# A change to a kernel

A Trainium2 kernel in raw Bass. Each change is traced through the code before it is run; then its result is given, and at the end why.

## The inputs

From the reference program:

~~~python
kernel_name = 'mk_decoder_preln_d1_seqx_r2_3ebc81'
~~~

The reference program's inputs, by name, type and shape:

~~~text
x: float32 [4, 2048, 512]
ctx_1024: float32 [4, 77, 512]
L0_attn_log_dt: float32 [64]
L0_attn_log_Lambda_real: float32 [64]
L0_attn_Lambda_imag: float32 [64]
L0_attn_V: complex64 [64, 64]
L0_attn_Vinv: complex64 [64, 64]
L0_xattn_Wq: float32 [512, 512]
L0_xattn_Wk: float32 [512, 512]
L0_xattn_Wv: float32 [512, 512]
L0_xattn_Wo: float32 [512, 512]
L0_ffn_W_exp: float32 [512, 2048]
L0_ffn_b_exp: float32 [2048]
L0_ffn_up_weights: float32 [11, 1024, 2, 2]
L0_ffn_up_bias: float32 [2048]
L0_ffn_down_weights: float32 [11, 1024, 2, 2]
L0_ffn_W_con: float32 [2048, 512]
L0_ffn_b_con: float32 [512]
L0_ffn_down_bias: float32 [512]
~~~

## The kernel

This version passes the check below. Parts that the changes do not touch are left out, as marked.

~~~python
import concourse.bass as bass
from concourse import mybir
from contextlib import ExitStack
import math
def decoder_layer(nc, x, ctxT, log_dt, log_re, lam_im, vt, vinv, wqT, wkT, wvT, woT, wexpT, bexp, upbias,
                  lo_up, lo_dn, hi_up, hi_dn, wcon, bcon, dbias, ident_in, out):
    F32, F32R, I32 = mybir.dt.float32, mybir.dt.float32r, mybir.dt.int32
    ALU = mybir.AluOpType
    ACT = mybir.ActivationFunctionType
    AX = mybir.AxisListType
    P = 128
    NB, S, D = x.shape
    HS = vt.shape[0]
    L = ctxT.shape[2] // x.shape[0]
    HID = wexpT.shape[0]
    NH = 16
    HD = D // NH
    KC = D // P
    HPC = P // HD
    CK = HPC * L
    LP = L + L % 2
# ... lines 22 to 25 left out
    VW = [2 * HD, HPC * HD, HPC * HD]
    V_AT = [0, VW[0], VW[0] + VW[1], sum(VW)]
    assert 2 * L <= P + L and 2 * P < CK <= 2 * P + KB
    MC = HID // P
    LOS = 7
    HIS = 4
    LOW = lo_up.shape[1]
    GT = 512
    LG = P // MC
    XS = 5
    STAGES = 8
    T = GT // P
    NG = NB * S // GT
# ... lines 39 to 49 left out
    x1_d = nc.dram_tensor("x1_scratch", [NB * S, D], F32).ap()
    x2_d = nc.dram_tensor("x2_scratch", [NB * S, D], F32).ap()
    x1_st = x1_d.rearrange("(t g p) d -> g p t d", t=NB, p=P)
    x1_ld = x1_d.rearrange("(g t p) d -> g p t d", t=T, p=P)
# ... lines 54 to 63 stand in the diff
    WB, RING, GR = 2, 7, 4
    wup_d = nc.dram_tensor("wup_scratch", [P, UNITS, 2, HW], F32).ap()
    wdn_d = nc.dram_tensor("wdn_scratch", [P, UNITS, 2, HW], F32).ap()
    raw = lambda a: a.bitcast(F32)
    rows = lambda w: w.rearrange("(k p) n -> p k n", p=P)
    base = -(-nc.sbuf_base // 64) * 64
    class Region:
        def __init__(self, at):
            self.at = at
        def put(self, name, shape, dt):
            size = 4 * math.prod(shape[1:])
            t = nc.alloc_sbuf_tensor_at(name, shape, dt, offset=self.at)
            self.at += -(-size // 32) * 32
            return t
    keep = Region(base)
    ident = keep.put("ident", [P, P], F32)
    up_b = keep.put("up_b", [P, MC], F32)
# ... lines 81 to 93 left out
    after_keep = keep.at
    r1 = Region(after_keep)
    xa = r1.put("xa", [P, XS, T, D], F32)
# ... lines 97 to 103 stand in the diff
    xt1l = r1.put("xt1l", [P, 2, KC, GT], F32R)
    rh = r1.put("rh", [P, NB * HS], F32R)
    rl = r1.put("rl", [P, NB * HS], F32R)
    wb_at = r1.at
    xg = r1.put("xg", [P, MC, D], F32)
    yd = nc.alloc_sbuf_tensor_at("yd", [P, MC, D], F32, offset=wb_at)
    wgd_at = r1.at
    wgd = r1.put("wgd", [P, LOW], F32)
# ... lines 112 to 114 left out
    while len(stage_at) < STAGES:
        stage_at.append(r1.at)
        r1.at += 4 * D
# ... lines 118 to 129 stand in the diff
    ktl = rs.put("ktl", [P, KC, NB * L], F32R)
    assert rs.at <= after_keep + 4 * 3 * T * D
# ... lines 132 to 143 stand in the diff
    vi_s = rt.put("vi_s", [HS, HS, 2], F32)
    vr, vi, avr, avi, avn, t0, t1 = (rt.put(n, [HS, HS], F32) for n in ("vr", "vi", "avr", "avi", "avn", "t0", "t1"))
    ur2, ui2, un2 = (rt.put(n, [HS, 2, HS], F32) for n in ("ur2", "ui2", "un2"))
# ... lines 147 to 163 stand in the diff
    wqh = r2.put("wqh", [P, KC, D], F32R)
    wq_raw = nc.alloc_sbuf_tensor_at("wq_raw", [P, KC, D], F32, offset=r2.at)
# ... lines 166 to 199 left out
    X = r3.put("X", [P, 2 * T, D], F32)
    rawx = r3.put("rawx", [P, 4, 2, GT], F32)
    spots = []
    for at, end in ((after_keep, after_keep + 4 * T * D), (r3.at, es_end)):
# ... lines 204 to 212 left out
    U = nc.alloc_sbuf_tensor_at("U", [P, 4, GT], F32, offset=after_keep + 4 * T * D)
    before = spots[-1] + 8 * GT
# ... lines 215 to 221 left out
    for at, end in ((r3.at, nc.sbuf_usable_end), (before, ring_at), (after_keep + 8 * T * D, free_first)):
        at = -(-at // 32) * 32
# ... lines 224 to 227 left out
    for at in spots[2 * PROD:]:
        places += [at, at + 4 * GT]
    assert len(places) >= 4 * HC
    G = [[nc.alloc_sbuf_tensor_at(f"G{q}_{c}", [P, GT], F32, offset=places[4 * c + q]) for c in range(HC)] for q in range(4)]
    ob2 = nc.alloc_sbuf_tensor_at("ob2", [P, D], F32, offset=places[4 * HC - 1])
    lo_at = [MC * (2 ** (s + 1) - 2) for s in range(LOS + 1)]
    tup = wgu[:, lo_at[LOS - 1]:lo_at[LOS]]
    tdn = wgd[:, lo_at[LOS - 1]:lo_at[LOS]]
    with ExitStack() as ctx:
        def sem(name):
            return ctx.enter_context(nc.semaphore(name))
        ps = ctx.enter_context(nc.psum_tensor("ps", [P, 8, 512], F32))
        s5_loaded, ident_loaded, kctx_loaded, wv_loaded = (
            sem(n) for n in ("s5_loaded", "ident_loaded", "kctx_loaded", "wv_loaded"))
        lo_loaded = [sem("lo_up_loaded"), sem("lo_dn_loaded")]
# ... lines 243 to 249 stand in the diff
        kt_stored, v_stored = sem("kt_stored"), sem("v_stored")
        lo_step, tup_ready, tdn_ready = sem("lo_step"), sem("tup_ready"), sem("tdn_ready")
        bits_step, sel_step, path_ready, mq_ready = sem("bits_step"), sem("sel_step"), sem("path_ready"), sem("mq_ready")
        piece_pe, piece_act = sem("piece_pe"), sem("piece_act")
        stage_out = [sem(f"stage_out{i}") for i in range(STAGES)]
# ... lines 255 to 289 left out
        SLOTS, HI_SLOTS = 28, 24
# ... lines 291 to 297 left out
        UP_BANK = {A11: 0, S2: 1, S3: 2, A12: 0, S1: 3, A22: 2, S4: 3}
        DN_BANK = {A11: 0, S2: 2, S3: 4, A12: 0, S1: 2, A22: 4, S4: 2}
# ... lines 300 to 317 left out
        def after(eng, s, n):
            if not (isinstance(n, int) and n == 0):
                eng.wait_ge(s, n)
        class Link:
            def __init__(self, eng, s, n=0):
                self.eng, self.s, self.n = eng, s, n
            def __call__(self, ins, meanwhile=None):
                self.n = self.n + 1
                ins.then_inc(self.s, 1)
                if meanwhile:
                    meanwhile()
                self.eng.wait_ge(self.s, self.n)
        class Slots:
# ... lines 331 to 334 left out
            def done(self, ins, n):
                ins.then_inc(self.s, n - self.last)
# ... lines 337 to 349 left out
        assert [(h, c) for h, _, _, c, _ in pieces] == [(0, 0), (1, 0), (1, 1), (2, 1), (3, 1), (3, 2), (3, 2)]
        def split3(pe, bank, parts, first=True, last=True, go_on=False):
            n = 3 * len(parts)
            i = 0
            for ah, al, bh, bl in parts:
                for a, b in ((ah, bh), (ah, bl), (al, bh)):
# ... lines 356 to 367 stand in the diff
        def pieces_at(g, c):
            first, m = group_end(g) - PER_GROUP[g], PER_GROUP[g]
            return range(first + (m * c + 3) // KC, first + (m * c + m + 3) // KC)
# ... lines 371 to 374 left out
        def _(sp):
            for k, v in enumerate((log_dt, log_re, lam_im)):
                sp.dma_start(sm[:, k:k + 1], v).then_inc(s5_loaded, 16)
            sp.dma_start(vt_s[:, :, :], vt).then_inc(s5_loaded, 16)
            sp.dma_start(vi_s[:, :, :], vinv).then_inc(s5_loaded, 16)
# ... lines 380 to 389 stand in the diff
            load_x(0)
            wexp_v = wexpT.rearrange("(c p) n -> p c n", p=P)
            for q in range(4):
                sp.dma_start(xu[:, 4 * q:4 * q + 4, :], wexp_v[:, 4 * q:4 * q + 4, :]).then_inc(xu_loaded[q], 16)
                if q == 0:
                    load_x(1)
            sp.dma_start(be[:, :], bexp).then_inc(bias_loaded, 16)
            sp.dma_start(ubg[:, :], upbias.rearrange("(l j) c -> c l j", j=MC), allow_slow_non_contiguous=True).then_inc(bias_loaded, 16)
            sp.wait_ge(kv_lo, KC)
# ... lines 399 to 413 stand in the diff
            def load_v(b):
# ... lines 415 to 421 stand in the diff
                sp.wait_ge(x1_loaded, g * 16)
# ... lines 423 to 450 stand in the diff
                        if g and g + 4 < NG:
                            load_x(g + 4)
                        n = g - (NG - 3)
# ... lines 454 to 469 stand in the diff
            sp.wait_ge(v_zero, 1)
            load_v(0)
            sp.dma_start(wo_raw[:, :, :], rows(woT)).then_inc(wo_loaded, 16)
# ... lines 473 to 480 left out
            def turn(g):
                sp.wait_ge(x1_loaded, g * 16 + 32)
# ... lines 483 to 490 stand in the diff
                for to, m in ((first, c), (second, c + HC)):
                    sp.dma_start(to, d[m].rearrange("p (a n) -> p a n", a=2)).then_inc(wc_loaded, 16)
            def store_wc(n):
                sp.wait_ge(wc_lo, 2 * n + 2)
                if n < HC:
                    to = wup_d[:, PROD * n:PROD * (n + 1)]
                else:
                    to = wdn_d.rearrange("p (j k) h n -> p j k h n", k=HC)[:, :, n - HC]
                sp.dma_start(to[:, :, 0], raw(wc_h[:, :, :])).then_inc(wc_stored, 16)
                sp.dma_start(to[:, :, 1], wc_s[:, :, :]).then_inc(wc_stored, 16)
# ... lines 501 to 564 left out
        @block.gpsimd
        def _(pool):
# ... lines 567 to 575 stand in the diff
                        new = new.rearrange("p (c o l) -> p c o l", o=2, l=n)
                        old = old.rearrange("p (c l) -> p c l", l=n).unsqueeze(2).broadcast_to([P, MC, 2, n])
                    else:
                        new = new.rearrange("p (h o) -> p h o", o=2)
                        old = old.unsqueeze(2).broadcast_to([P, MC * n, 2])
                    ins = nc.gpsimd.tensor_tensor(new, new, old, ALU.mult)
                    if s < LOS - 1:
                        link(ins)
                    else:
                        ins.then_inc(ready, 1)
            low_paths(wgu, True, lo_loaded[0], tup_ready)
            nc.gpsimd.memset(mhalf[:, :], -0.5).then_inc(half_ready, 1)
            def rsqrt(n, read, count):
# ... lines 589 to 592 left out
                pool.wait_ge(ln_pow, n + 1)
                nc.gpsimd.tensor_tensor(nmr[:, :], nmean[:, :], rstd[:, :], ALU.mult).then_inc(ln_ready, 1)
# ... lines 595 to 615 stand in the diff
                        nc.gpsimd.memset(kh[:, b].bitcast(F32), 0.0)
                        nc.gpsimd.memset(kl[:, b].bitcast(F32), 0.0).then_inc(k_zero, 1)
            pool.wait_ge(s5_done, KC * NG)
            nc.gpsimd.memset(vh[:, :, :].bitcast(F32), 0.0)
            nc.gpsimd.memset(vl[:, :, :].bitcast(F32), 0.0)
            for e in es:
# ... lines 622 to 635 stand in the diff
                    e = es[t % 2][:, :, 0:CK].rearrange("p f (h k) -> p f h k", k=L)
                    r = rinv[:, t % 2, :].rearrange("p (f h) -> p f h", f=KC)
                    for f in range(KC):
                        mul = nc.gpsimd.tensor_tensor(e[:, f], e[:, f], r[:, f].unsqueeze(2).broadcast_to([P, HPC, L]), ALU.mult)
# ... lines 640 to 677 left out
        def _(act):
# ... lines 679 to 685 left out
            def apply(xs, xn, ready):
                for t in range(T):
                    ins = apply_tile(xs, xn, t)
                ins.then_inc(ready, 1)
# ... lines 690 to 696 left out
            def hi1_piece(g, c):
                act.wait_ge(t1_done, KC * g + c + 1)
                A(xt1h[:, g % 2, c, :], ps[:, c, :], ACT.Copy).then_inc(hi1_done, 1)
# ... lines 700 to 702 left out
            for f in range(KC):
                act.wait_ge(kv_pe, f + 1)
                A(kth[:, f, :], ps[:, 4 + f, 0:NB * L], ACT.Copy).then_inc(kv_hi, 1)
            act.wait_ge(r_zero, 1)
            for k in range(NB):
# ... lines 708 to 710 left out
                for h in range(min(2, NB - k)):
                    half = slice(h * HS, (h + 1) * HS)
                    hi = A(rh[half, (k + h) * HS:(k + h + 1) * HS], ps[half, k, 0:HS], ACT.Copy, scale=2.0)
# ... lines 714 to 732 stand in the diff
                apply(x1[:, g % 4], xn2, xn2_ready)
            def hi_pre(out, n):
# ... lines 735 to 741 stand in the diff
                        if g + 1 < NG:
# ... lines 743 to 745 left out
                    if g == NG - 2 and c == 1:
                        act.wait_ge(wq_loaded, 16)
                        act.wait_ge(x1_stored, 16 * (NG - 4))
                        A(wqh[:, :, :], wq_raw[:, :, :], ACT.Copy, scale=SCALE).then_inc(wq_hi, 1)
# ... lines 750 to 781 left out
            def attn_act(g, has):
# ... lines 783 to 802 left out
                def exp(t):
                    if has(0):
# ... lines 805 to 813 left out
                        A(e, e, ACT.Exp).then_inc(exp_done, 1)
# ... lines 815 to 833 left out
                if g == NG:
# ... lines 835 to 837 left out
                    act.wait_ge(wc_stored, 32 * NG)
# ... lines 839 to 846 stand in the diff
                exp(2)
# ... lines 848 to 852 left out
                if isinstance(g, int) and g == 0:
                    act.wait_ge(wo_loaded, 16)
                    A(woh[:, :, :], wo_raw[:, :, :], ACT.Copy).then_inc(wo_hi, 1)
            attn_loop(act, attn_act)
            def gelu(p, c, q, i, chunk, src=None):
# ... lines 858 to 860 left out
                A(dst, dst if src is None else src, ACT.Gelu, bias=up_b[:, chunk:chunk + 1]).then_inc(gelu_done, 1)
# ... lines 862 to 915 left out
        def _(dve):
# ... lines 917 to 964 left out
            def moments(n, others=(None,) * 4):
# ... lines 966 to 976 left out
                V.tensor_scalar(var_e[:, :], sq[:, :], 1.0 / D, EPS, ALU.mult, ALU.add).then_inc(ln_var, 1)
# ... lines 978 to 983 left out
            picks = Link(dve, sel_step)
            def bit_masks():
                dve.wait_ge(ident_loaded, 16)
                V.tensor_reduce(same[:, :], ident[:, :].rearrange("p (c l) -> p l c", l=LG), AX.X, ALU.add)
                for b in range(HIS):
                    cols = ident[:, :].rearrange("p (a v r) -> p v a r", v=2, r=LG << b)
                    for v in range(2):
                        ins = V.tensor_reduce(bits[:, b, v:v + 1], cols[:, v], AX.XY, ALU.add)
                ins.then_inc(bits_step, 1)
# ... lines 993 to 1046 stand in the diff
                dve.wait_ge(s5_pe, k + 1)
# ... lines 1048 to 1063 stand in the diff
                    half = slice(h * HS, (h + 1) * HS)
                    cols = slice((k + h) * HS, (k + h + 1) * HS)
                    lo = V.scalar_tensor_tensor(rl[half, cols], ps[half, k, 0:HS], 2.0,
                                                rh[half, cols].bitcast(F32), ALU.mult, ALU.subtract)
                lo.then_inc(r_lo, 1)
            def lo1_piece(g, c):
                dve.wait_ge(hi1_done, KC * g + c + 1)
                sub(xt1l[:, g % 2, c, :], ps[:, c, :], xt1h[:, g % 2, c, :]).then_inc(lo1_done, 1)
# ... lines 1072 to 1076 left out
            def spread2(g, tiles):
# ... lines 1078 to 1080 left out
                if tiles[-1] == T - 1:
                    ins.then_inc(ln_step, 1)
            def moments2(g):
                moments(NG + g)
            def lo_pre(out, hi, n):
                dve.wait_ge(pre_hi, n + 1)
                sub(out, ps[:, n % KC, :], hi).then_inc(pre_lo, 1)
# ... lines 1088 to 1155 left out
            def attn_dve(g, has):
# ... lines 1157 to 1228 left out
                lo_v(3)
                if g == NG:
# ... lines 1231 to 1238 stand in the diff
                lo_x(2)
                residual(0, -1)
# ... lines 1241 to 1266 left out
            add = lambda o, a, b: V.tensor_tensor(o, a, b, ALU.add)
# ... lines 1268 to 1381 left out
        def _(pe):
# ... lines 1383 to 1386 left out
            for f in range(KC):
                for k in range(KC):
                    mm = pe.matmul(ps[:, 4 + f, 0:NB * L], wk[:, k, f * P:(f + 1) * P], cT[:, k, :], start=(k == 0), stop=(k == KC - 1))
                mm.then_inc(kv_pe, 1)
            flat = lambda w: w[:, :, :].rearrange("q a p -> q (a p)")
            pe.wait_ge(s5_dve, 2)
            U = (flat(ur2), flat(ui2), flat(un2))
            pe.wait_ge(wv_loaded, 16)
            for k in range(NB):
                if k == 0:
                    two(ps[:, 0, 0:HS], U[0], vr[:, :], U[2], vi[:, :])
                    two(ps[0:HS, 0, 128:256], vr[:, :], U[0], vi[:, :], U[2])
                    mm = two(ps[0:HS, 0, 256:384], vr[:, :], U[1], vi[:, :], U[0])
                else:
                    pe.wait_ge(s5_dve, 3 + k)
                    wr, wi = wr2[k - 1][:, :], wi2[k - 1][:, :]
                    mm = two(ps[:, k, 0:HS], wr, avr[:, :], wi, avn[:, :])
                    if k < NB - 1:
# ... lines 1405 to 1413 stand in the diff
                    pe.wait_ge(xn1_ready, T * g + 2 * h + 2)
                    for b in range(2 * KC):
# ... lines 1416 to 1418 left out
                        mm = pe.transpose(ps[:, c, at:at + P], xn1[:, (h * 2 * KC + b) * P:(h * 2 * KC + b + 1) * P], ident[:, :])
                        if h == 1 and b % 2 == 1:
                            mm.then_inc(t1_done, 1)
            def out1(g, c):
# ... lines 1423 to 1425 left out
                for b in range(2):
                    for h in range(2):
# ... lines 1428 to 1430 left out
                        mm = split3(pe, ps[:, 4 + n % 2, out_at - w:out_at],
                                    [(xt1h[:, g % 2, c, sl], xt1l[:, g % 2, c, sl], rh[:, 0:w], rl[:, 0:w])],
                                    first=(h == 0), last=(h == 1))
                mm.then_inc(s5_done, 1)
            def piece(n):
                after(pe, piece_act, max(n - 1, 0))
                bank = ps[:, 6 + n % 2, :]
                if n < BL:
                    c = n - LU
                    if c == 0:
                        pe.wait_ge(tup_ready, 1)
# ... lines 1442 to 1477 stand in the diff
                for t in range(T):
                    mm = pe.transpose(bank[:, t * P:(t + 1) * P], xn2[:, t, c * P:(c + 1) * P], ident[:, :])
                return mm
            def query(bank, o):
                cols = slice(o * P, (o + 1) * P)
                return split3(pe, bank, [(wqh[:, k, cols], wql[:, k, cols], xt2h[:, k, :], xt2l[:, k, :]) for k in range(KC)])
# ... lines 1484 to 1490 stand in the diff
                else:
                    pe.wait_ge(xn2_ready, 1)
# ... lines 1493 to 1506 left out
            pe.wait_ge(piece_act, PIECES)
            def turn3(p, i, bank):
# ... lines 1509 to 1512 left out
                mm.then_inc(x3_pe, 1)
# ... lines 1514 to 1722 left out
    by_chunk = lambda v: f(v.reshape(hid // 128, 128).T)
# ... lines 1724 to 1757 left out
~~~

## The check

Each version is built for the chip and then run in the instruction-level simulator with its race detector on. The run must end, and the outputs must be finite and agree with the reference within bounds. A version can fail by a data race, a semaphore race, a deadlock, NaN or inf, wrong values, a read of memory that it has not written, or a refusal by the build. The simulator fills memory that was never written with NaN and refuses most reads of bytes that still belong to an earlier tile. The race detector takes semaphore waits and drains, with what follows from them, as order. Queue order serves between TensorE's matmuls and transposes, except in the row-tile case below; on another engine it does not order a compute instruction's write after an earlier compute instruction's read, whatever the distance. It also counts as data races, when nothing orders them, two engines on one PSUM bank and 32-partition quadrant, reads included; two matmuls from different row tiles of one tiling mode into one bank and quadrant; and two Pool instructions in which different Q7 cores both read or both write the same 16 partitions, the cores being counted from each operand's start partition. A wait on an engine's compute instruction covers its earlier compute instructions. Most reads of SBUF or PSUM bytes last written under another tensor's name are refused, padding included.

## Change 1, to the kernel above

~~~diff
--- before.py
+++ after.py
@@ -54,10 +54,14 @@
     x2_g = x2_d.rearrange("(g t p) d -> g p t d", t=T, p=P)
     out_g = out.rearrange("b s d -> (b s) d").rearrange("(g t p) d -> g p t d", t=T, p=P)
     kt_d = nc.dram_tensor("kt_scratch", [2, P, KC, NB * L], F32).ap()
-    v_d = nc.dram_tensor("v_scratch", [2, L, NB, D], F32).ap()
+    VT = -(-NB * L // P)
+    v_rows = [min(P, NB * L - P * i) for i in range(VT)]
+    v_d = nc.dram_tensor("v_scratch", [2, NB * L, D], F32).ap()
+    wl_d = nc.dram_tensor("wlow_scratch", [HID, D], F32).ap()
+    wh_d = nc.dram_tensor("whigh_scratch", [HID, D], F32).ap()
     wu_d = nc.dram_tensor("wu_scratch", [MC, P, D], F32).ap()
     wd_d = nc.dram_tensor("wd_scratch", [MC, P, D], F32).ap()
-    b_d = nc.dram_tensor("b_scratch", [P, MC], F32).ap()
+    b_d = [nc.dram_tensor(n, [4, D], F32).ap() for n in ("blow_scratch", "bhigh_scratch")]
     PROD, HC, HW = 7, MC // 2, D // 2
     UNITS = HC * PROD
     NP = NG // 2
@@ -97,7 +101,9 @@
     wa_at = r1.at
     xu = r1.put("xu", [P, MC, D], F32)
     yg = nc.alloc_sbuf_tensor_at("yg", [P, MC, D], F32, offset=wa_at)
-    mq = [r1.put(n, [P, MC, P], F32) for n in ("mq_up", "mq_dn")]
+    mq = [r1.put("mq_up", [P, MC, P], F32)]
+    mq_dn_at = r1.at
+    mq.append(r1.put("mq_dn", [P, MC, P], F32))
     xn1 = r1.put("xn1", [P, T * D], F32)
     xt1_at = r1.at
     xt1h = r1.put("xt1h", [P, 2, KC, GT], F32R)
@@ -118,12 +124,16 @@
     stage = [nc.alloc_sbuf_tensor_at(f"stage{i}", [P, D], F32, offset=at) for i, at in enumerate(stage_at)]
     paths = [r1.put(n, [P, MC, MC], F32) for n in ("path_up", "path_dn")]
     be = r1.put("be", [P, MC], F32)
-    blo = r1.put("blo", [P, MC], F32)
+    ubs = r1.put("ubs", [P, MC], F32)
     bg = r1.put("bg", [P, MC], F32)
     ubg = r1.put("ubg", [P, MC], F32)
     bits = r1.put("bits", [P, HIS, 2], F32)
     same = r1.put("same", [P, LG], F32)
-    assert r1.at <= nc.sbuf_usable_end
+    sel, tree = [], []
+    for m, n in enumerate(("up", "dn")):
+        sel.append([r1.put(f"sel_{n}{b}", [P, MC, 1 << (b if m == 0 else HIS - 1 - b), 2], F32) for b in range(HIS)])
+        tree.append([r1.put(f"tree_{n}{i}", [P, MC, 4 << i], F32) for i in range(2)])
+    assert r1.at <= nc.sbuf_usable_end, (r1.at, nc.sbuf_usable_end)
     rs = Region(after_keep + 4 * T * D)
     cT = rs.put("cT", [P, KC, NB * L], F32)
     kth = rs.put("kth", [P, KC, NB * L], F32R)
@@ -132,12 +142,14 @@
     rs = Region(wb_at)
     wk = rs.put("wk", [P, KC, D], F32)
     wv = rs.put("wv", [P, KC, D], F32)
-    vsh = rs.put("vsh", [L, NB, D], F32R)
-    vsl = rs.put("vsl", [L, NB, D], F32R)
+    vsh = rs.put("vsh", [P, VT, D], F32R)
+    vsl = rs.put("vsl", [P, VT, D], F32R)
     assert rs.at <= wgd_at
     half_at = lambda t, i: xt1_at + 4 * KC * GT * (2 * t + i)
-    hw_at = [half_at(0, 1), after_keep]
-    hw = [nc.alloc_sbuf_tensor_at(n, [P, MC, HIS, MC // 2, 2, 2], F32, offset=at) for n, at in zip(("hw_up", "hw_dn"), hw_at)]
+    hw_up = nc.alloc_sbuf_tensor_at("hw_up", [P, MC, HIS, MC // 2, 2, 2], F32, offset=half_at(0, 1))
+    hw_dn = nc.alloc_sbuf_tensor_at("hw_dn", [P, MC, HIS, MC // 2, 2, 2], F32, offset=mq_dn_at)
+    rest = [hw_up] + [nc.alloc_sbuf_tensor_at(f"rest{i}", [P, MC, HIS, MC // 4 >> i, 2, 2], F32, offset=half_at(i % 2, 0))
+                      for i in range(HIS - 1)]
     rt = Region(half_at(1, 1))
     sm = rt.put("sm", [HS, 32], F32)
     vt_s = rt.put("vt_s", [HS, HS, 2], F32)
@@ -147,17 +159,6 @@
     wr2 = [rt.put(f"wr2_{k}", [HS, 2 * HS], F32) for k in range(NB - 1)]
     wi2 = [rt.put(f"wi2_{k}", [HS, 2 * HS], F32) for k in range(NB - 1)]
     assert rt.at <= half_at(1, 1) + 4 * KC * GT
-    sel, rest, tree = [], [], []
-    for m, n in enumerate(("up", "dn")):
-        rt = Region(half_at(m, 0))
-        other = rt.at
-        rt.at += 4 * MC * HIS * MC
-        sel.append([rt.put(f"sel_{n}{b}", [P, MC, 1 << (b if m == 0 else HIS - 1 - b), 2], F32) for b in range(HIS)])
-        rest.append([hw[m]] + [nc.alloc_sbuf_tensor_at(f"rest_{n}{i}", [P, MC, HIS, MC // 4 >> i, 2, 2], F32,
-                                                       offset=hw_at[m] if i % 2 else other)
-                               for i in range(HIS - 1)])
-        tree.append([rt.put(f"tree_{n}{i}", [P, MC, 4 << i], F32) for i in range(2)])
-        assert rt.at <= half_at(m, 0) + 4 * KC * GT
     r2 = Region(after_keep)
     x1 = r2.put("x1", [P, 4, T, D], F32)
     free_first = r2.at
@@ -243,7 +244,9 @@
         xu_loaded = [sem(f"xu_loaded{q}") for q in range(4)]
         bias_loaded, yg_loaded = sem("bias_loaded"), sem("yg_loaded")
         hw_loaded = [sem("hw_up_loaded"), sem("hw_dn_loaded")]
-        blo_stored, bg_loaded = sem("blo_stored"), sem("bg_loaded")
+        bg_loaded, ubs_loaded, upb_ready, pool_sel = sem("bg_loaded"), sem("ubs_loaded"), sem("upb_ready"), sem("pool_sel")
+        xg_loaded = [sem(f"xg_loaded{q}") for q in range(4)]
+        yd_loaded = [sem(f"yd_loaded{q}") for q in range(4)]
         s5_act, s5_dve, s5_pe = sem("s5_act"), sem("s5_dve"), sem("s5_pe")
         r_zero, r_hi, r_lo = sem("r_zero"), sem("r_hi"), sem("r_lo")
         kv_pe, kv_hi, kv_lo = sem("kv_pe"), sem("kv_hi"), sem("kv_lo")
@@ -356,12 +359,11 @@
                     mm = pe.matmul(bank, a, b, start=first and i == 0, stop=last and i == n - 1, skip_group_check=go_on)
                     i += 1
             return mm
-        LU, BL, UH, BH, DH, DL = 0, MC, MC + 1, 2 * MC + 1, 2 * MC + 2, 3 * MC + 2
-        PIECES = 4 * MC + 2
-        PER_GROUP = [6, 6, 5, 0, 4, 4, 4, 5, 4, 4, 4, 4, 0, 5, 5, 6]
+        LU, BL, UH, DH, BH, DL = 0, MC, MC + 4, 2 * MC + 4, 3 * MC + 4, 3 * MC + 8
+        PIECES = 4 * MC + 8
+        PER_GROUP = [6, 6, 4, 4, 4, 4, 4, 4, 4, 4, 4, 4, 4, 5, 5, 6]
         assert sum(PER_GROUP) == PIECES and len(PER_GROUP) == NG
-        staged = lambda n: n - (n > BL) - (n > BH)
-        stage_turns = lambda n: 16 * (staged(n) // STAGES)
+        stage_turns = lambda n, i: 16 * ((n - i + STAGES - 1) // STAGES)
         xslot = lambda g: (g + 3) % XS
         x_turns = lambda g: 16 * (g // XS + 1)
         group_end = lambda g: sum(PER_GROUP[:g + 1])
@@ -380,10 +382,9 @@
             sp.dma_start(ident[:, :], ident_in).then_inc(ident_loaded, 16)
             sp.dma_start(cT[:, :, :], ctxT).then_inc(kctx_loaded, 16)
             sp.dma_start(wk[:, :, :], rows(wkT)).then_inc(kctx_loaded, 16)
+            sp.dma_start(wv[:, :, :], rows(wvT)).then_inc(wv_loaded, 16)
             by_row = lambda w: w.rearrange("q s k e -> q (s k e)").unsqueeze(0).broadcast_to([MC, P, HIS * (MC // 2) * 4])
-            sp.dma_start(hw[0][:, :, :, :, :, :], by_row(hi_up)).then_inc(hw_loaded[0], 16)
-            sp.dma_start(hw[1][:, :, :, :, :, :], by_row(hi_dn)).then_inc(hw_loaded[1], 16)
-            sp.dma_start(wv[:, :, :], rows(wvT)).then_inc(wv_loaded, 16)
+            sp.dma_start(hw_up[:, :, :, :, :, :], by_row(hi_up)).then_inc(hw_loaded[0], 16)
             sp.dma_start(wgu[:, :], lo_up).then_inc(lo_loaded[0], 16)
             def load_x(g):
                 sp.dma_start(xa[:, xslot(g), :, :], x_g[g]).then_inc(x_loaded[xslot(g)], 16)
@@ -399,15 +400,17 @@
             sp.dma_start(kt_d[0], raw(kth[:, :, :])).then_inc(kt_stored, 16)
             sp.dma_start(kt_d[1], raw(ktl[:, :, :])).then_inc(kt_stored, 16)
             sp.dma_start(wgd[:, :], lo_dn).then_inc(lo_loaded[1], 16)
-            sp.wait_ge(path_ready, 2)
             load_x(2)
-            sp.wait_ge(kv_lo, KC + NB)
-            sp.dma_start(v_d[0], raw(vsh[:, :, :])).then_inc(v_stored, 16)
-            sp.dma_start(v_d[1], raw(vsl[:, :, :])).then_inc(v_stored, 16)
+            sp.wait_ge(kv_lo, KC + VT)
+            for hl, t in ((0, vsh), (1, vsl)):
+                full = NB * L // P
+                sp.dma_start(v_d[hl, 0:full * P].rearrange("(i p) n -> p i n", p=P), raw(t[:, 0:full, :])).then_inc(v_stored, 16)
+                sp.dma_start(v_d[hl, full * P:], raw(t[0:v_rows[full], full, :])).then_inc(v_stored, 16)
             sp.wait_ge(kt_stored, 32)
             load_x(3)
             load_x(4)
-            sp.wait_ge(v_stored, 32)
+            sp.dma_start(hw_dn[:, :, :, :, :, :], by_row(hi_dn)).then_inc(hw_loaded[1], 16)
+            sp.wait_ge(v_stored, 64)
             def load_k(b):
                 for hl, t in ((0, kh), (1, kl)):
                     sp.dma_start(raw(t[:, b % 2, :, 0:L]), kt_d[hl, :, :, b * L:(b + 1) * L]).then_inc(k_loaded, 16)
@@ -415,7 +418,7 @@
                 for hl, t in ((0, vh), (1, vl)):
                     for h, r, n, c, at in pieces:
                         to = V_AT[c] + h * HD
-                        src = v_d[hl, r:r + n, b, :].rearrange("k (f n) -> k f n", f=KC)
+                        src = v_d[hl, b * L + r:b * L + r + n, :].rearrange("k (f n) -> k f n", f=KC)
                         sp.dma_start(raw(t[at:at + n, :, to:to + HD]),
                                      src[:, :, h * HD:(h + 1) * HD]).then_inc(v_loaded, 16)
             def load_x1(g):
@@ -423,28 +426,45 @@
                 sp.dma_start(x1[:, g % 4, :, :], x1_ld[g]).then_inc(x1_loaded, 16)
             def piece_out(n):
                 sp.wait_ge(piece_act, n + 1)
-                if n == BL:
-                    sp.dma_start(b_d, blo[:, :]).then_inc(blo_stored, 16)
-                    sp.wait_ge(blo_stored, 16)
-                    sp.dma_start(bg[:, :], b_d.rearrange("(l j) c -> c l j", j=MC), allow_slow_non_contiguous=True).then_inc(bg_loaded, 16)
-                    return
-                if n == BH:
-                    return
-                src, out = stage[staged(n) % STAGES][:, :], stage_out[staged(n) % STAGES]
+                src, out = stage[n % STAGES], stage_out[n % STAGES]
                 if n < BL:
-                    c = n - LU
-                    sp.dma_start(xg[c * LG:(c + 1) * LG, :, :], src).then_inc(out, 16)
+                    sp.dma_start(wl_d[P * (n - LU):P * (n - LU + 1)], src[:, :]).then_inc(out, 16)
+                elif n < UH:
+                    sp.dma_start(b_d[0][n - BL:n - BL + 1], src[0:1, :]).then_inc(out, 16)
+                elif n < DH:
+                    sp.dma_start(wu_d[n - UH], src[:, :]).then_inc(out, 16)
                 elif n < BH:
-                    sp.dma_start(wu_d[n - UH], src).then_inc(out, 16)
+                    sp.dma_start(wh_d.rearrange("(p j) n -> j p n", j=MC)[n - DH], src[:, :]).then_inc(out, 16)
                 elif n < DL:
-                    sp.dma_start(yd[n - DH:P:MC, :, :], src).then_inc(out, 16)
+                    sp.dma_start(b_d[1][n - BH:n - BH + 1], src[0:1, :]).then_inc(out, 16)
                 else:
-                    to = wd_d.rearrange("j (c l) n -> c l j n", c=MC)
-                    sp.dma_start(to[n - DL], src).then_inc(out, 16)
+                    sp.dma_start(wd_d.rearrange("j (c l) n -> c l j n", c=MC)[n - DL], src[:, :]).then_inc(out, 16)
+            def staged(n):
+                for i, out in enumerate(stage_out):
+                    sp.wait_ge(out, stage_turns(n, i))
+            def regrouped(n):
+                if n == BL - 1:
+                    staged(BL)
+                    by_group = wl_d.rearrange("(p j) n -> p j n", j=MC)
+                    for q in range(4):
+                        sp.dma_start(xg[:, 4 * q:4 * q + 4, :], by_group[:, 4 * q:4 * q + 4, :]).then_inc(xg_loaded[q], 16)
+                    sp.dma_start(yg[:, :, :], wcon.rearrange("(p j) n -> p j n", j=MC)).then_inc(yg_loaded, 16)
+                elif n == UH + 3:
+                    staged(UH)
+                    sp.dma_start(bg[:, :], b_d[0].rearrange("a (q j) -> (a q) j", j=MC)).then_inc(bg_loaded, 16)
+                elif n == BH - 1:
+                    staged(BH)
+                    by_chunk = wh_d.rearrange("(c p) n -> p c n", p=P)
+                    for q in range(4):
+                        sp.dma_start(yd[:, 4 * q:4 * q + 4, :], by_chunk[:, 4 * q:4 * q + 4, :]).then_inc(yd_loaded[q], 16)
+                elif n == DL + 3:
+                    staged(DL)
+                    sp.dma_start(ubs[:, :], b_d[1].rearrange("a (q p) -> p (a q)", p=P), allow_slow_non_contiguous=True).then_inc(ubs_loaded, 16)
             for g in range(NG):
                 for c in range(KC):
                     for n in pieces_at(g, c):
                         piece_out(n)
+                        regrouped(n)
                     if c == 1:
                         if g:
                             stored(sp, x1_stored, g - 1)
@@ -454,16 +474,13 @@
                         if n in (0, 1):
                             after(sp, x1_loaded, n * 16)
                             sp.dma_start(x1[:, n, :, :], x1_ld[n]).then_inc(x1_loaded, 16)
-                    if (g, c) == (3, 0):
-                        sp.wait_ge(piece_pe, BL)
-                        sp.dma_start(yg[:, :, :], wcon.rearrange("(p j) n -> p j n", j=MC)).then_inc(yg_loaded, 16)
                 sp.wait_ge(x1_ready, KC * g + KC)
                 sp.dma_start(x1_st[g], xa[:, xslot(g), :, :]).then_inc(x1_stored, 16)
                 if g == 8:
                     sp.wait_ge(k_zero, 1)
                     load_k(0)
                 if g == 11:
-                    sp.wait_ge(piece_pe, DL)
+                    sp.wait_ge(piece_pe, BH)
                     sp.dma_start(wq_raw[:, :, :], rows(wqT)).then_inc(wq_loaded, 16)
             stored(sp, x1_stored, NG - 1)
             load_x1(2)
@@ -483,8 +500,8 @@
                 store_x2(g)
                 sp.dma_start(x1[:, (g + 2) % 4, :, :], x1_ld[g + 2]).then_inc(x1_loaded, 16)
             def load_wc(n):
-                for out in stage_out:
-                    sp.wait_ge(out, stage_turns(PIECES))
+                for i, out in enumerate(stage_out):
+                    sp.wait_ge(out, stage_turns(PIECES, i))
                 after(sp, wc_stored, 32 * n)
                 d, c = (wu_d, n) if n < HC else (wd_d, n - HC)
                 first, second = (wc_s[:, 0:3:2], wc_s[:, 3:6:2]) if n < HC else (wc_s[:, 0:4:3], wc_s[:, 2:6:3])
@@ -567,9 +584,9 @@
             nc.gpsimd.memset(rh[:, :].bitcast(F32), 0.0)
             nc.gpsimd.memset(rl[:, :].bitcast(F32), 0.0).then_inc(r_zero, 1)
             link = Link(pool, lo_step)
-            def low_paths(w, up, loaded, ready):
+            def low_paths(w, up, loaded, ready, stages=range(1, LOS)):
                 pool.wait_ge(loaded, 16)
-                for s in range(1, LOS):
+                for s in stages:
                     n = 2 ** s
                     old, new = w[:, lo_at[s - 1]:lo_at[s]], w[:, lo_at[s]:lo_at[s + 1]]
                     if up:
@@ -595,21 +612,56 @@
             rsqrt(0, xn1_ready, 0)
             def high_matrix(m):
                 pool.wait_ge(path_ready, m + 1)
-                if m == 0:
-                    out = mq[0][:, :, :].rearrange("p j (c l) -> p (j c) l", l=LG)
-                    path = paths[0][:, :, :].rearrange("p j c -> p (j c)").unsqueeze(2).broadcast_to([P, MC * MC, LG])
-                    eye = same[:, :].unsqueeze(1).broadcast_to([P, MC * MC, LG])
-                else:
-                    out = mq[1][:, :, :].rearrange("p j (l c) -> p j l c", l=LG)
-                    path = paths[1][:, :, :].unsqueeze(2).broadcast_to([P, MC, LG, MC])
-                    eye = same[:, :].unsqueeze(1).unsqueeze(3).broadcast_to([P, MC, LG, MC])
+                out = mq[m][:, :, :].rearrange("p j (c l) -> p (j c) l", l=LG)
+                path = paths[m][:, :, :].rearrange("p j c -> p (j c)").unsqueeze(2).broadcast_to([P, MC * MC, LG])
+                eye = same[:, :].unsqueeze(1).broadcast_to([P, MC * MC, LG])
                 nc.gpsimd.tensor_tensor(out, path, eye, ALU.mult).then_inc(mq_ready, 1)
-            low_paths(wgd, False, lo_loaded[1], tdn_ready)
+            picks = Link(pool, pool_sel)
+            def pick(out, first, second, b, shape):
+                mask = [bits[:, b, v:v + 1].unsqueeze(2) for v in range(2)]
+                if len(shape) == 4:
+                    mask = [m.unsqueeze(3) for m in mask]
+                nc.gpsimd.tensor_tensor(out, first, mask[0].broadcast_to(shape), ALU.mult)
+                picks(nc.gpsimd.tensor_tensor(second, second, mask[1].broadcast_to(shape), ALU.mult))
+                picks(nc.gpsimd.tensor_tensor(out, out, second, ALU.add))
+            def pick_down(b):
+                pool.wait_ge(bits_step, 1)
+                pool.wait_ge(hw_loaded[1], 16)
+                step, q = 1 << b, MC // 2 >> b
+                ends = [hw_dn[:, :, b, 0:MC // 2:step, v, :] for v in range(2)]
+                pick(sel[1][b][:, :, :, :], ends[0], ends[1], b, [P, MC, q, 2])
+                for s in range(b + 1, HIS):
+                    w = hw_dn[:, :, s].rearrange("p j q o i -> p j q (o i)")
+                    pick(w[:, :, 0:MC // 2:2 * step, :], w[:, :, 0:MC // 2:2 * step, :], w[:, :, step:MC // 2:2 * step, :], b, [P, MC, q // 2, 4])
+            def join_down():
+                n, first = 2, sel[1][HIS - 1][:, :, 0, :]
+                for s, out in zip(range(HIS - 2, -1, -1), (tree[1][0][:, :, :], tree[1][1][:, :, :], paths[1][:, :, :])):
+                    new = out.rearrange("p j (h i) -> p j h i", i=2)
+                    old = first.unsqueeze(3).broadcast_to([P, MC, n, 2])
+                    ins = nc.gpsimd.tensor_tensor(new, old, sel[1][s][:, :, :, :], ALU.mult)
+                    if s:
+                        picks(ins)
+                    first, n = out, 2 * n
+                pool.wait_ge(path_ready, 1)
+                ins.then_inc(path_ready, 1)
             rsqrt(1, xn1_ready, T)
             for g in range(NG - 1):
                 rsqrt(g + 2, xn1_ready, T * (g + 2))
-                if g < 2:
-                    high_matrix(g)
+                if g == 0:
+                    high_matrix(0)
+                if g == 1:
+                    low_paths(wgd, False, lo_loaded[1], tdn_ready, range(1, LOS - 1))
+                if g == 2:
+                    low_paths(wgd, False, lo_loaded[1], tdn_ready, range(LOS - 1, LOS))
+                if g == 3:
+                    pick_down(0)
+                if g == 4:
+                    pick_down(1)
+                    pick_down(2)
+                if g == 5:
+                    pick_down(3)
+                    join_down()
+                    high_matrix(1)
                 if g == 8:
                     pool.wait_ge(piece_pe, DH)
                     for b in range(2):
@@ -622,14 +674,17 @@
                 z = nc.gpsimd.memset(e[:, :, CK:CKP], 0.0)
             z.then_inc(v_zero, 1)
             pool.wait_ge(v_zero, 1)
+            pool.wait_ge(ubs_loaded, 16)
+            pool.wait_ge(bias_loaded, 32)
+            nc.gpsimd.tensor_tensor(up_b[:, :], ubs[:, :], ubg[:, :], ALU.add).then_inc(upb_ready, 1)
             def norm(g, has):
                 if not has(0):
                     return
                 if has(1):
                     rsqrt(NG + 1 + g, xn2_ready, g + 1)
                 if g == 0:
-                    for out in stage_out:
-                        pool.wait_ge(out, stage_turns(PIECES))
+                    for i, out in enumerate(stage_out):
+                        pool.wait_ge(out, stage_turns(PIECES, i))
                     nc.gpsimd.memset(pt2[:, :, :].bitcast(F32), 0.0).then_inc(p_zero, 1)
                 for t in range(T):
                     pool.wait_ge(rinv_ready, T * g + t + 1)
@@ -714,19 +769,18 @@
                 hi.then_inc(r_hi, 1)
                 if k == NB - 1:
                     apply1(0)
-                act.wait_ge(kv_pe, KC + k + 1)
-                A(vsh[:, k, :], ps[0:L, 4 + k, :], ACT.Copy).then_inc(kv_hi, 1)
+                if k < VT:
+                    act.wait_ge(kv_pe, KC + k + 1)
+                    A(vsh[0:v_rows[k], k, :], ps[0:v_rows[k], 4 + k, :], ACT.Copy).then_inc(kv_hi, 1)
             for c in range(KC):
                 hi1_piece(0, c)
             apply1(1)
             def piece_back(n):
                 act.wait_ge(piece_pe, n + 1)
                 bank = ps[:, 6 + n % 2, :]
-                if n in (BL, BH):
-                    ins = A(blo[:, :] if n == BL else up_b[:, :], bank[:, 0:MC], ACT.Copy)
-                else:
-                    after(act, stage_out[staged(n) % STAGES], stage_turns(n))
-                    ins = A(stage[staged(n) % STAGES][:, :], bank, ACT.Copy)
+                after(act, stage_out[n % STAGES], 16 * (n // STAGES))
+                rows = 1 if BL <= n < UH or BH <= n < DL else P
+                ins = A(stage[n % STAGES][0:rows, :], bank[0:rows], ACT.Copy)
                 ins.then_inc(piece_act, 1)
             def apply2(g):
                 act.wait_ge(ln_ready, NG + g + 1)
@@ -735,7 +789,6 @@
                 act.wait_ge(pre_pe, n + 1)
                 A(out, ps[:, n % KC, :], ACT.Copy).then_inc(pre_hi, 1)
             act.wait_ge(tup_ready, 1)
-            act.wait_ge(tdn_ready, 1)
             for g in range(NG):
                 for c in range(KC):
                     for d in {0: (0, 1), 1: (2, 3)}.get(c, ()):
@@ -839,8 +892,9 @@
                     for o in SPLIT_ORDER:
                         hi_x3(0, o)
                 if isinstance(g, int) and g == 0:
-                    for out in stage_out:
-                        act.wait_ge(out, stage_turns(PIECES))
+                    act.wait_ge(upb_ready, 1)
+                    for i, out in enumerate(stage_out):
+                        act.wait_ge(out, stage_turns(PIECES, i))
                     act.wait_ge(p_zero, 1)
                 hi_p(0, 0)
                 hi_x(2)
@@ -993,54 +1047,33 @@
             def pick(out, first, second, b):
                 picks(V.tensor_scalar(out, first, bits[:, b, 0:1], None, ALU.mult))
                 return V.scalar_tensor_tensor(out, second, bits[:, b, 1:2], out, ALU.mult, ALU.add)
-            def pick_bit(m, i):
-                b = HIS - 1 - i if m == 0 else i
-                cur, left = rest[m][i], HIS - i
+            def pick_up(i):
+                b = HIS - 1 - i
+                cur = rest[i]
                 if i == 0:
                     dve.wait_ge(bits_step, 1)
-                    dve.wait_ge(hw_loaded[m], 16)
-                if m == 0:
-                    ends = cur[:, :, b].rearrange("p j q o i -> p j (q o) i")
-                    last = pick(sel[m][b][:, :, :, :].rearrange("p j q o -> p j (q o)"), ends[:, :, :, 0], ends[:, :, :, 1], b)
-                else:
-                    for o in range(2):
-                        last = pick(sel[m][b][:, :, :, o], cur[:, :, b, :, 0, o], cur[:, :, b, :, 1, o], b)
-                if left > 1:
-                    to = rest[m][i + 1][:, :, :, :, :, :]
-                    if m == 0:
-                        part = cur[:, :, :, :, :, :].rearrange("p j s (h q) o i -> p (j s) h (q o i)", h=2)
-                        to = to.rearrange("p j s q o i -> p (j s) (q o i)")
-                    else:
-                        part = cur[:, :, :, :, :, :].rearrange("p j s (q h) o i -> p (j s q) h (o i)", h=2)
-                        to = to.rearrange("p j s q o i -> p (j s q) (o i)")
+                    dve.wait_ge(hw_loaded[0], 16)
+                ends = cur[:, :, b].rearrange("p j q o i -> p j (q o) i")
+                last = pick(sel[0][b][:, :, :, :].rearrange("p j q o -> p j (q o)"), ends[:, :, :, 0], ends[:, :, :, 1], b)
+                if b:
+                    part = cur[:, :, :, :, :, :].rearrange("p j s (h q) o i -> p (j s) h (q o i)", h=2)
+                    to = rest[i + 1][:, :, :, :, :, :].rearrange("p j s q o i -> p (j s) (q o i)")
                     last = pick(to, part[:, :, 0], part[:, :, 1], b)
                 picks(last)
-            def join(m):
-                n = 2
-                at = range(HIS) if m == 0 else range(HIS - 1, -1, -1)
-                first = sel[m][at[0]][:, :, 0, :]
-                outs = [tree[m][0][:, :, :], tree[m][1][:, :, :], paths[m][:, :, :]]
-                for s, out in zip(at[1:], outs):
-                    w = sel[m][s]
-                    if m == 0:
-                        new = out.rearrange("p j (o l) -> p j o l", o=2)
-                        old = first.unsqueeze(2).broadcast_to([P, MC, 2, n])
-                        w = w[:, :, :, :].rearrange("p j l o -> p j o l")
-                    else:
-                        new = out.rearrange("p j (h i) -> p j h i", i=2)
-                        old = first.unsqueeze(3).broadcast_to([P, MC, n, 2])
-                        w = w[:, :, :, :]
-                    ins = V.tensor_tensor(new, old, w, ALU.mult)
+            def join_up():
+                n, first = 2, sel[0][0][:, :, 0, :]
+                for s, out in enumerate((tree[0][0][:, :, :], tree[0][1][:, :, :], paths[0][:, :, :])):
+                    new = out.rearrange("p j (o l) -> p j o l", o=2)
+                    old = first.unsqueeze(2).broadcast_to([P, MC, 2, n])
+                    ins = V.tensor_tensor(new, old, sel[0][s + 1][:, :, :, :].rearrange("p j l o -> p j o l"), ALU.mult)
                     if 2 * n < MC:
                         picks(ins)
                     first, n = out, 2 * n
                 ins.then_inc(path_ready, 1)
             sub = lambda o, a, b: V.tensor_tensor(o, a, b.bitcast(F32), ALU.subtract)
             bit_masks()
-            for i in range(HIS):
-                pick_bit(0, i)
-            join(0)
             for f in range(KC):
+                pick_up(f)
                 dve.wait_ge(kv_hi, f + 1)
                 sub(ktl[:, f, :], ps[:, 4 + f, 0:NB * L], kth[:, f, :]).then_inc(kv_lo, 1)
             for k in range(NB):
@@ -1048,16 +1081,14 @@
                 if k < NB - 1:
                     V.tensor_copy(wr2[k][:, :], ps[0:HS, k, 128:128 + 2 * HS])
                     V.tensor_copy(wi2[k][:, :], ps[0:HS, k, 256:256 + 2 * HS]).then_inc(s5_dve, 1)
-                dve.wait_ge(kv_hi, KC + k + 1)
-                sub(vsl[:, k, :], ps[0:L, 4 + k, :], vsh[:, k, :]).then_inc(kv_lo, 1)
+                if k < VT:
+                    dve.wait_ge(kv_hi, KC + k + 1)
+                    n = v_rows[k]
+                    sub(vsl[0:n, k, :], ps[0:n, 4 + k, :], vsh[0:n, k, :]).then_inc(kv_lo, 1)
                 if k == 0:
-                    pick_bit(1, 0)
+                    join_up()
                 if k == 1:
                     stats1(0)
-                if k == 2:
-                    for i in range(1, HIS):
-                        pick_bit(1, i)
-                    join(1)
             for k in range(NB):
                 dve.wait_ge(r_hi, k + 1)
                 for h in range(min(2, NB - k)):
@@ -1231,8 +1262,8 @@
                     low_weights(g - 1, 0)
                     low_weights(g - 1, 1)
                 if isinstance(g, int) and g == 0:
-                    for out in stage_out:
-                        dve.wait_ge(out, stage_turns(PIECES))
+                    for i, out in enumerate(stage_out):
+                        dve.wait_ge(out, stage_turns(PIECES, i))
                     dve.wait_ge(p_zero, 1)
                 lo_p(0, 0)
                 shift(2)
@@ -1405,9 +1436,11 @@
                         two(ps[0:HS, k, 128:256], avr[:, :], wr, avn[:, :], wi)
                         mm = two(ps[0:HS, k, 256:384], avr[:, :], wi, avi[:, :], wr)
                 mm.then_inc(s5_pe, 1)
+                if k == VT:
+                    break
                 pe.wait_ge(kv_lo, k + 1)
                 for c in range(KC):
-                    mm = pe.matmul(ps[0:L, 4 + k, :], cT[:, c, k * L:(k + 1) * L], wv[:, c, :], start=(c == 0), stop=(c == KC - 1))
+                    mm = pe.matmul(ps[0:v_rows[k], 4 + k, :], cT[:, c, k * P:k * P + v_rows[k]], wv[:, c, :], start=(c == 0), stop=(c == KC - 1))
                 mm.then_inc(kv_pe, 1)
             def t1(g):
                 for h in range(2):
@@ -1442,36 +1475,39 @@
                     if c % 4 == 0:
                         pe.wait_ge(xu_loaded[c // 4], 16)
                     mm = pe.matmul(bank, tup[:, c * P:(c + 1) * P], xu[:, c, :], start=True, stop=True)
-                elif n == BL:
-                    pe.wait_ge(bias_loaded, 32)
-                    for c in range(MC):
-                        mm = pe.matmul(bank[:, c:c + 1], tup[:, c * P:(c + 1) * P], be[:, c:c + 1], start=True, stop=True)
-                elif n < BH:
+                elif n < UH:
+                    if n == BL:
+                        pe.wait_ge(bias_loaded, 32)
+                    for i in range(4):
+                        c = 4 * (n - BL) + i
+                        mm = pe.matmul(bank[0:1, i * P:(i + 1) * P], be[:, c:c + 1], tup[:, c * P:(c + 1) * P], start=True, stop=True)
+                elif n < DH:
                     j = n - UH
                     if j == 0:
                         pe.wait_ge(mq_ready, 1)
-                        for out in stage_out:
-                            pe.wait_ge(out, stage_turns(UH))
-                    for k in range(KC):
-                        cols = slice(k * P, (k + 1) * P)
+                    if j % 4 == 0:
+                        pe.wait_ge(xg_loaded[j // 4], 16)
+                    for i in range(KC):
+                        cols = slice(i * P, (i + 1) * P)
                         mm = pe.matmul(bank[:, cols], xg[:, j, cols], mq[0][:, j, :], start=True, stop=True)
-                elif n == BH:
-                    pe.wait_ge(bg_loaded, 16)
-                    pe.matmul(bank[:, 0:MC], ident[:, :], ubg[:, :], start=True, stop=True)
-                    for j in range(MC):
-                        mm = pe.matmul(bank[:, j:j + 1], mq[0][:, j, :], bg[:, j:j + 1], start=False, stop=True, skip_group_check=True)
-                elif n < DL:
+                elif n < BH:
                     j = n - DH
                     if j == 0:
                         pe.wait_ge(mq_ready, 2)
                         pe.wait_ge(yg_loaded, 16)
                     mm = pe.matmul(bank, mq[1][:, j, :], yg[:, j, :], start=True, stop=True)
+                elif n < DL:
+                    if n == BH:
+                        pe.wait_ge(bg_loaded, 16)
+                    for i in range(4):
+                        j = 4 * (n - BH) + i
+                        mm = pe.matmul(bank[0:1, i * P:(i + 1) * P], bg[:, j:j + 1], mq[0][:, j, :], start=True, stop=True)
                 else:
                     c = n - DL
                     if c == 0:
                         pe.wait_ge(tdn_ready, 1)
-                        for out in stage_out:
-                            pe.wait_ge(out, stage_turns(DL))
+                    if c % 4 == 0:
+                        pe.wait_ge(yd_loaded[c // 4], 16)
                     mm = pe.matmul(bank, tdn[:, c * P:(c + 1) * P], yd[:, c, :], start=True, stop=True)
                 mm.then_inc(piece_pe, 1)
             def turn2(bank, c):
@@ -1484,7 +1520,7 @@
             pe.wait_ge(ident_loaded, 16)
             pe.wait_ge(r_lo, NB)
             t1(0)
-            pe.wait_ge(kv_lo, KC + NB)
+            pe.wait_ge(kv_lo, KC + VT)
             for g in range(NG):
                 if g + 1 < NG:
                     t1(g + 1)
~~~

### Trace

1. Hunks in order.
 - DRAM: `v_d` flattened to NB*L rows; `wl_d`, `wh_d` added; `b_d` becomes two [4, D] tensors.
 - SBUF: `mq_dn_at`; `blo` becomes `ubs`; `sel` and `tree` get space of their own in `r1`; `vsh`/`vsl` become [P, VT, D]; `hw_dn` moves onto `mq_dn`; `rest` exists for up only.
 - Semaphores: `blo_stored` leaves; `ubs_loaded`, `upb_ready`, `pool_sel`, `xg_loaded`, `yd_loaded` come.
 - Pieces: order LU, BL(4), UH, DH, BH(4), DL; 72 in all; `stage_turns(n, i)`.
 - SP: load order, `piece_out`, `regrouped`. Pool: `low_paths(wgd…)` split over g = 1 and 2, `pick_down`, `join_down`, the `up_b` add. ACT: `vsh` rows, `piece_back`, and `act.wait_ge(tdn_ready, 1)` removed. DVE: up tree only. PE: new piece bodies and V by 128-row tiles.

2. Sizes. `ps[:, 4 + f, 0:NB * L]` for f < KC and eight banks fit KC = 4, so D = 512, T = 4; HIS = 4 levels fit MC = 16, HID = 2048. `half = slice(h * HS, (h + 1) * HS)` over two halves gives HS = 64. Old `ps[0:L, 4 + k, :]` for k < NB keeps NB at most 4.

3. Piece count. LU 0, BL 16, UH 20, DH 36, BH 52, DL 56, PIECES 72. `PER_GROUP` is 6+6+11*4+5+5+6 = 72, with 16 entries. Closed by the assert.

4. Stage counts. `stage_turns(n, i)` = 16*((n-i+7)//8) counts pieces below n in slot i: n = 16 gives 32 for every slot; n = 20 gives 48 for i = 0..3 and 32 for the rest. ACT waits 16*(n//8) before a reuse. Piece n's DMA is issued by `piece_out(n)` before `regrouped(n)`, so `staged` waits only on issued DMAs. No deadlock there.

5. Does yg overwrite xu too soon? `regrouped(15)` follows `piece_act` 16, which follows PE's pieces 0..15, the only readers of `xu`. Pieces 16..19 read `be` and `tup`. Closed. `yd` over `xg` at n = 51: UH pieces end at 35. Closed. `wq_raw` after `piece_pe` 52: DH pieces, the readers of `yg`, are 36..51. Closed.

6. `pick_down(0)`: step 1, q 8, `sel[1][0]` is [P,16,8,2], shapes agree; levels 1..3 shrink to positions 0,2,4,6. `pick_down(2)`: step 4, q 2, result at 0. `pick_down(3)`: q 1 and no further level. The first product is covered by the wait on the second, since a wait on an engine's compute instruction covers its earlier compute instructions. All operands start at partition 0, so each Q7 core keeps its own partitions. `hw_dn` takes 16*4*8*4*4 = 8192 bytes, exactly `mq_dn`; it is dead when `high_matrix(1)` writes, because `path_ready` 2 follows its last readers. Closed.

7. `path_ready` has two incrementers. In `join_down` the wait stands after the instruction that increments, so it orders nothing by itself. But `high_matrix(0)` at g = 0 already waited for DVE's 1 on the same queue. Closed.

8. The bias rows: `bank[0:1, …]` with one stationary column writes partition 0; ACT copies `bank[0:rows]` with rows = 1; SP stores `src[0:1, :]`. Reader and writer agree. The V rows written per tile are `v_rows[k]`, and the stores read only those. Closed.

9. The removed wait. ACT read neither `wgd` nor `tdn` in the printed code, yet it held `tdn_ready` ahead of the loop that calls `piece_back`. What did that wait protect? `piece_back` writes `stage[n % STAGES]`, and the stage addresses begin in a list made right after `wgd`; `while len(stage_at) < STAGES` appends space only for the stages that list lacks. The list's lines are left out, so the bytes in `r1` are counted.

10. `xa` 40960, `xu` 32768, two `mq` 16384, `xn1` 8192, `xt1h` and `xt1l` 32768, `xg` 32768: 163840. `lo_at[7]` = 16*254 = 4064 columns, so `wgd` and `wgu` hold 16256 each: 196352. With NB = 4, `rh` and `rl` add 2048: 198400. Eight fresh stages add 16384, making 214784, above the about 208 KiB that the Trainium skill's SBUF page gives as usable on trn2. So at least one stage lies in memory already counted.

11. The dead part of each weight buffer is levels 0..5: `lo_at[6]` = 2016 columns, 8064 bytes, or three stages. Three in `wgu` alone leave five fresh: 208640, then `paths` 2048, the small tensors about 320 and the new `sel`/`tree` 2*(1920+768) = 5376, giving 216384, over. Three in each leave two fresh: 202496 + 2048 + 320 + 5376 = 210240, leaving about 2,600 for `keep`, which may fit. Together with the two old waits (`tup_ready`, `tdn_ready`), this points to stages lying in the low levels of both `wgu` and `wgd`.

12. The order now. `lo_dn` is loaded into `wgd` early; Pool multiplies levels 1..5 at g = 1 and level 6 at g = 2, reading levels 0..5. ACT's pieces 0..5 belong to group 0 and 6..11 to group 1, and fill all eight stages in that time. The remaining wait, `tup_ready`, covers `wgu` only. Nothing orders ACT's stage write, or SP's read of it, with the `lo_dn` DMA or Pool's accesses of those bytes. That is a data race, and it also destroys the low levels.

13. A second place. Pool zeroes `kh`/`kl` after `piece_pe` DH = 36 and SP loads them at g = 8, but `mq[0]` is now read again by pieces 52..55 in group 12. Previously every `mq[0]` reader came before DH. Where `kh` lies is left out; if it lies over `mq_up`, it is a later fault of the same kind.

14. Weighing: the arithmetic of the new pieces and the Pool tree closes. The space of step 11 is tight but may fit. The earliest fault is the removed `tdn_ready` wait, with stages that by the byte count share `wgd`; the race would be met in group 0 or 1, ahead of any wrong value at the end. The forecast is a data race; the remaining doubt is the left-out stage list.

Verdict before the run: it fails with a data race (chance of passing: 22 in 100).

### Result

The version failed with a data race.

~~~text
RaceCondition: Single-core race (core 0)
WRITE(wgd_76) without proper synchronization with prior op READ(stage3_81) that updates stage_out3 to 16, but this WRITE only waited on stage_out3 >= 0. The prior op is SDMA packets on HWDGE queue of SP (qSPDynamicHW) engines 0,1,2,3,4,5,6,7,8,9,10,11,12,13,14,15 (#33 on engine 0).
Prior Instruction I-266 :  SP DMACopy wait:S[piece_act]>=4 out=[dt.float32@wlow_scratch_set+196608:[[512, 128], [1, 512]]] in=[dt.float32@stage3_81_set:[[512, 128], [1, 512]]] queue=qSPDynamicHW mode=Copy oob_is_err=True cce_op=AluOpType.bypass single_packet=False ant_dge_precooked=True  update:S[stage_out3]+=16
Current Instruction I-1939 :  PL TensorTensor wait:S[lo_dn_loaded]>=16 out=[dt.float32@wgd_76_set+32:[[4064, 128], [1, 64]]] in=[dt.float32@wgd_76_set+32:[[4064, 128], [1, 64]], dt.float32@wgd_76_set:[[4064, 128], [1, 32], [0, 2]]] op=AluOpType.mult  update:S[lo_step]++1
~~~

## Trying a fix

Step 12: I-266 is SP's store of piece 3 from `stage3`, I-1939 Pool's level 1 write of `wgd`, with only `lo_dn_loaded` awaited. Finish `wgd` before ACT's loop and restore its `tdn_ready` wait. Step 13's likely slip is mended too: `kh` waits for DL.

~~~diff
--- before.py
+++ after.py
@@ -477,5 +477,5 @@
                 sp.wait_ge(x1_ready, KC * g + KC)
                 sp.dma_start(x1_st[g], xa[:, xslot(g), :, :]).then_inc(x1_stored, 16)
-                if g == 8:
+                if g == 13:
                     sp.wait_ge(k_zero, 1)
                     load_k(0)
@@ -645,4 +645,5 @@
                 pool.wait_ge(path_ready, 1)
                 ins.then_inc(path_ready, 1)
+            low_paths(wgd, False, lo_loaded[1], tdn_ready)
             rsqrt(1, xn1_ready, T)
             for g in range(NG - 1):
@@ -650,8 +651,4 @@
                 if g == 0:
                     high_matrix(0)
-                if g == 1:
-                    low_paths(wgd, False, lo_loaded[1], tdn_ready, range(1, LOS - 1))
-                if g == 2:
-                    low_paths(wgd, False, lo_loaded[1], tdn_ready, range(LOS - 1, LOS))
                 if g == 3:
                     pick_down(0)
@@ -663,6 +660,6 @@
                     join_down()
                     high_matrix(1)
-                if g == 8:
-                    pool.wait_ge(piece_pe, DH)
+                if g == 13:
+                    pool.wait_ge(piece_pe, DL)
                     for b in range(2):
                         nc.gpsimd.memset(kh[:, b].bitcast(F32), 0.0)
@@ -790,4 +787,5 @@
                 A(out, ps[:, n % KC, :], ACT.Copy).then_inc(pre_hi, 1)
             act.wait_ge(tup_ready, 1)
+            act.wait_ge(tdn_ready, 1)
             for g in range(NG):
                 for c in range(KC):
~~~

All of Pool's accesses of `wgd` up to level 6 now precede `tdn_ready`, and ACT's first stage write follows it; this order stood in the passing kernel. Zeroing `kh` after piece 55 should add no cycle, since those pieces end in group 12 and SP waits at the end of group 13. The remaining risk is a second overlay in left-out lines, such as `ubs` under `es`, read late by Pool. Chance of passing: 70 in 100.

The patched version passed the check.

The run confirms the cure of the `wgd` race; the patched version was not run on a chip. The try's "only `lo_dn_loaded` awaited" holds for that instruction: Pool had passed `rsqrt(3, …)` on `xn1_ready` before. It gives up the spread of the down paths over groups 1 and 2 and the `kh` load at group 8. The `kh` hunks guess at a left-out address, were not tested alone and are not proven.

## Why change 1 failed

The checker wants a semaphore path from a DMA's read to a compute engine's later write of the same bytes; the Trainium skill's architecture page says engines synchronize only through semaphores. Before the change, ACT's wait gave the opposite order, with Pool's writes first: paths finished, then stage writes, then `piece_act` and SP's read. The wait alone, with Pool's calls left late, would lock up (inferred). A chip is harmed too: stage data can replace low levels before Pool multiplies them, spoiling `tdn`.

The trace in hindsight. Right cause. Steps 9 to 12 decided it: the removed wait, the byte count that put stages inside `wgd`, and Pool's late accesses. One sentence of step 12 is too wide: "Nothing orders" passes over `rsqrt(g + 2, xn1_ready, T * (g + 2))`, by its arguments a wait on ACT, which puts Pool's late products after the ACT stage writes that precede the awaited work; SP's read of the stage is what no wait of Pool covers. Steps 9 to 11 rested on the left-out stage list and on `wgu`'s unprinted placement; the message settles that a stage shares `wgd`, and `stage3` at its start fits three stages before it. The `lo_dn` DMA pair of step 12 is not reported, and whether it raced stays open; the patched version orders it through `tdn_ready`. Step 13 also stays open: the patched version zeroes `kh` after `piece_pe` DL = 56, past pieces 52 to 55, but whether `kh` lies over `mq_up` is unprinted, and no run reported that fault.

To carry over. When a change deletes a wait on an engine that never touches the guarded tensor, check by byte addresses whether that engine's later accesses, or those of engines ordered behind it, land in the same memory, and whether the guarded work was also moved later.
